# A change to a kernel

A Trainium2 kernel in Tile for eight cores. Each change is traced through the code before it is run; then its result is given, and at the end why.

## The inputs

From the reference program:

~~~python
kernel_name = 'mk_xattn_ffn_d1_seqx_r4_a539ad'
_drawn_inputs = setup_float32
def setup_float32(seed: int=0):
    np.random.seed(seed)
    _w = jnp.asarray
    def _rec_inputs():
        import jax
        import jax.numpy as jnp
        _rk = jax.random.key(0)
        x = 0.0003765 + 1 * jax.random.normal(jax.random.fold_in(_rk, 1), (8, 256, 512), jnp.float32)
        _lenS = 256 - jax.random.randint(jax.random.fold_in(_rk, 7), (8,), 0, max(1, 256 // 4) + 1, jnp.int32)
        _lenS2 = 256 - jax.random.randint(jax.random.fold_in(_rk, 8), (8,), 0, max(1, 256 // 4) + 1, jnp.int32)
        _ctx_2048P = jax.random.normal(jax.random.fold_in(_rk, 11), (8, 16, 512), jnp.float32)
        _ctx_2048c = jax.random.dirichlet(jax.random.fold_in(_rk, 511), 0.3 * jnp.ones((16,), jnp.float32), (8, 256))
        _ctx_2048t = jnp.einsum('bsk,bkd->bsd', _ctx_2048c, _ctx_2048P)
        _ctx_2048t = _ctx_2048t * jax.lax.rsqrt(jnp.mean(jnp.square(_ctx_2048t)) + 1e-12) * 0.953939
        ctx_2048 = -0.000292821 + 1.00034 * (_ctx_2048t + 0.3 * jax.random.normal(jax.random.fold_in(_rk, 611), (8, 256, 512), jnp.float32))
        return (x, ctx_2048)
    x, ctx_2048 = _rec_inputs()
    def _L0_xattn_setup():
        import jax, jax.numpy as jnp
        import numpy as np
        key = jax.random.key(0)
        k1, k2, k3, k4, k5 = jax.random.split(key, 5)
        B, D_MODEL, L = (2, 256, 512)
        HEAD_DIM = 8
        H = D_MODEL // HEAD_DIM
        return {'k': jax.random.normal(k1, (B, D_MODEL, L), dtype=jnp.float32), 'v': jax.random.normal(k2, (B, D_MODEL, L), dtype=jnp.float32), 'q': jax.random.normal(k3, (B, D_MODEL, L), dtype=jnp.float32), 'ssm_kernel': jax.random.normal(k4, (H, L), dtype=jnp.float32), 'D': jax.random.normal(k5, (H,), dtype=jnp.float32), 'head_dim': HEAD_DIM}
    _L0_xattn_all = _L0_xattn_setup()
    _L0_xattn_in = {k: v for k, v in _L0_xattn_all.items() if k in ('ssm_kernel', 'D')}
    del _L0_xattn_all
    def _L0_ffn_setup():
        import jax, jax.numpy as jnp
        import numpy as np
        HIDDEN = 512
        INTER = 2048
        BATCH, LOCAL_SEQ = (2, 1024)
        key = jax.random.key(0)
        k1, k2, k3 = jax.random.split(key, 3)
        h_shard = jax.random.normal(k1, (BATCH, LOCAL_SEQ, HIDDEN), dtype=jnp.float32)
        w_gate_up = jax.random.normal(k2, (2 * INTER, HIDDEN), dtype=jnp.float32) * 0.02
        w_down = jax.random.normal(k3, (HIDDEN, INTER), dtype=jnp.float32) * 0.02
        return {'h_shard': h_shard, 'w_gate_up': w_gate_up, 'w_down': w_down}
    _L0_ffn_all = _L0_ffn_setup()
    _L0_ffn_in = {k: v for k, v in _L0_ffn_all.items() if k in ('w_gate_up', 'w_down')}
    del _L0_ffn_all
    return {'x': x, 'ctx_2048': ctx_2048, 'L0_xattn_ssm_kernel': _L0_xattn_in['ssm_kernel'], 'L0_xattn_D': _L0_xattn_in['D'], 'L0_ffn_w_gate_up': _L0_ffn_in['w_gate_up'], 'L0_ffn_w_down': _L0_ffn_in['w_down']}
def setup_float32(seed=0):
    import zlib
    import numpy as np
    out = dict(_drawn_inputs(seed))
    spreads = {}
    factors = {'L0_ffn_w_gate_up': 8.0, 'L0_ffn_w_down': 8.0}
    for name, (base, spread) in spreads.items():
        noise = np.random.default_rng([zlib.crc32(name.encode()), seed]).standard_normal(out[name].shape)
        drawn = base * np.exp(spread * noise) if base else spread * noise
        out[name] = jnp.asarray(drawn.astype(out[name].dtype))
    for name, factor in factors.items():
        out[name] = (out[name] * factor).astype(out[name].dtype)
    return out
def setup_inputs():
    return {k: jnp.asarray(v).astype(jnp.bfloat16) for k, v in setup_float32(0).items()}
~~~

## The kernel

This version passes the check below.

~~~python
import concourse.bass as bass
from concourse import mybir
from concourse.masks import make_identity
BF16 = mybir.dt.bfloat16
F32 = mybir.dt.float32
ALU = mybir.AluOpType
ACTF = mybir.ActivationFunctionType
EPS = 1e-5
GROUPS = [list(range(8))]
def input_shard_spec():
    ax = ("core_a", "core_b", "hbm")
    return {
        "x": (None, ax, None),
        "ctx_2048": (None, ax, None),
        "L0_xattn_ssm_kernel": (ax, None),
        "L0_xattn_D": (ax,),
        "L0_ffn_w_gate_up": (ax, None),
        "L0_ffn_w_down": (None, ax),
    }
def raw(ap, offset, dims):
    return bass.AP(tensor=ap.tensor, offset=ap.offset + offset, ap=[list(ap.ap[0])] + dims)
def kernel(tc, ins, outs):
    nc = tc.nc
    out = outs[0]
    x = ins["x"][:, :, :].rearrange("(t b) q l -> t q b l", t=2)
    ctx = ins["ctx_2048"][:, :, :].rearrange("(t b) q l -> t q b l", t=2)
    sk, dd = ins["L0_xattn_ssm_kernel"], ins["L0_xattn_D"]
    wgu = ins["L0_ffn_w_gate_up"][:, :].rearrange("(c p) h -> c p h", p=128)
    wd = ins["L0_ffn_w_down"][:, :].rearrange("(c p) i -> p c i", p=128)
    E = mybir.EngineType
    with tc.manual_schedule(engines={E.PE, E.Activation, E.DVE, E.Pool, E.SP}), tc.sbuf_pool(name="sbuf", bufs=1) as sb, tc.psum_pool(name="psum", bufs=1) as ps, \
            tc.tile_pool(name="dram", bufs=1, space=bass.MemoryType.DRAM) as dr:
        def tile(name, shape, dt=BF16, **kw):
            return sb.tile(shape, dt, name=name, **kw)
        def bank(name, shape, dt, tag, bufs):
            return ps.tile(shape, dt, name=name, tag=tag, bufs=bufs)
        ident = tile("ident", [128, 128])
        ctx_sb = [tile(f"ctx{t}", [128, 512]) for t in range(2)]
        x_sb = [tile(f"x{t}", [128, 512]) for t in range(2)]
        wg_sb = [tile(f"wg{c}", [128, 512]) for c in range(4)]
        wd_sb = tile("wd_sb", [128, 4, 256])
        d_bc = tile("d_bc", [128, 4])
        zero = tile("zero", [128, 512])
        pad = dr.tile([4, 256], BF16, name="pad")
        toepA = tile("toepA", [128, 4, 384])
        toep0 = tile("toep0", [128, 4, 128])
        mhalf = tile("mhalf", [128, 1], F32)
        scr = tile("scr", [128, 1])
        z4 = tile("z4", [4, 128])
        nc.vector.memset(z4[:], 0.0)
        nc.vector.memset(zero[:], 0.0)
        nc.scalar.dma_start(out=pad[:, 0:128], in_=z4[:])
        nc.sync.dma_start(out=ctx_sb[0][:], in_=ctx[0])
        nc.sync.dma_start(out=pad[:, 128:256], in_=sk[:, 0:128])
        nc.sync.dma_start(out=x_sb[0][:], in_=x[0])
        ska = sk[:]
        nc.sync.dma_start(out=toepA[:], in_=bass.AP(tensor=ska.tensor, offset=ska.offset + 1,
                                                    ap=[[1, 128], [512, 4], [1, 384]]))
        nc.sync.dma_start(out=wg_sb[0][:], in_=wgu[0])
        pa = pad[:]
        nc.sync.dma_start(out=toep0[:], in_=bass.AP(tensor=pa.tensor, offset=pa.offset + 1,
                                                    ap=[[1, 128], [256, 4], [1, 128]]))
        nc.sync.dma_start(out=ctx_sb[1][:], in_=ctx[1])
        nc.sync.dma_start(out=wg_sb[1][:], in_=wgu[1])
        nc.sync.dma_start(out=x_sb[1][:], in_=x[1])
        for c in range(2, 4):
            nc.sync.dma_start(out=wg_sb[c][:], in_=wgu[c])
        nc.sync.dma_start(out=wd_sb[:], in_=wd)
        nc.scalar.activation(scr[:], zero[:, 0:1], ACTF.Silu)
        make_identity(nc, ident[:])
        nc.gpsimd.memset(mhalf[:], -0.5)
        nc.gpsimd.dma_start(out=d_bc[:], in_=bass.AP(tensor=dd[:].tensor, offset=dd[:].offset, ap=[[0, 128], [1, 4]]))
        wp = bank("wp", [128, 512], F32, "yp", 3)
        for _ in range(6):
            nc.tensor.matmul(wp[:], zero[:, 0:128], zero[:], start=True, stop=True)
        wgT = [tile(f"wgT{c}", [128, 4, 128]) for c in range(4)]
        wdT = tile("wdT", [128, 2, 512])
        wgA = [tile(f"wgA{c}", [128, 8, 512]) for c in range(4)]
        wdA = tile("wdA", [128, 8, 1024])
        cols = [(0, 0, 512), (1, 0, 256), (1, 256, 256)]
        every = [tile(f"every{k}", [128, 8, n]) for k, (_, _, n) in enumerate(cols)]
        fin = [tile(f"fin{k}", [128, n]) for k, (_, _, n) in enumerate(cols)]
        k2 = [tile(f"k2_{t}", [128, 16, 64]) for t in range(2)]
        q2 = [tile(f"q2_{t}", [128, 16, 64]) for t in range(2)]
        kv = [tile(f"kv_{t}", [128, 16, 144]) for t in range(2)]
        x2 = [tile(f"x2_{t}", [128, 512], F32) for t in range(2)]
        xnT = [tile(f"xnT_{t}", [128, 4, 128]) for t in range(2)]
        hT = [tile(f"hT_{t}", [128, 16, 128]) for t in range(2)]
        with tc.collective(replica_groups=GROUPS, sems=8,
                           shared_outs=[a[:] for a in wgA] + [wdA[:]] + [e[:] for e in every]) as cc:
            def broadcast(k, dst, src):
                inc = cc.remote_dma_broadcast_einops(dst, src, remote_sem=cc.sems[k], repeat="R p f -> S p R f")
                cc.wait_inc(cc.sems[k], inc, acquire=[dst])
            def transpose4(src):
                pt = bank("pt", [128, 4, 128], BF16, "mix", 3)
                for b in range(4):
                    nc.tensor.transpose(pt[:, b, :], src(b), ident[:])
                return pt
            def rstd(stats, tag):
                mv = tile(f"mv{tag}", [128, 2], F32)
                ve = tile(f"ve{tag}", [128, 1], F32)
                rs = tile(f"rs{tag}", [128, 1], F32)
                nc.vector.bn_aggr(out=mv[:], in_=stats)
                nc.vector.tensor_scalar(out=ve[:], in0=mv[:, 1:2], scalar1=EPS, scalar2=None, op0=ALU.add)
                nc.gpsimd.tensor_tensor(out=rs[:], in0=ve[:], in1=mhalf[:], op=ALU.pow)
                return mv, rs
            V, A, G = nc.vector, nc.scalar, nc.gpsimd
            S = {}
            def k_rev(t, eng):
                S["cr", t] = tile(f"cr{t}", [128, 4, 128])
                eng.tensor_copy(out=S["cr", t][:], in_=raw(ctx_sb[t][:], 127, [[128, 4], [-1, 128]]))
            def k_tr(t):
                pt = transpose4(lambda b: S["cr", t][:, b, :])
                S["k", t] = pt[:].rearrange("p a (h e) -> p (a h) e", h=4)
            def k_main(t):
                V.tensor_copy(out=k2[t][:, :, 0:32], in_=S["k", t])
            def k_dup(t):
                A.copy(out=k2[t][:, :, 32:48], in_=S["k", t][:, :, 0:16])
            def k_sq(t):
                A.activation(kv[t][:, :, 0:32], k2[t][:, :, 0:32], ACTF.Square)
            def k_mul(t, d, eng):
                n = 32 if d < 4 else 16
                eng.tensor_mul(out=kv[t][:, :, d * 32:d * 32 + n], in0=k2[t][:, :, 0:n], in1=k2[t][:, :, d * 4:d * 4 + n])
            def q_stats(t):
                st = tile(f"sta{t}", [128, 6], F32)
                V.bn_stats(out=st[:], in_=x_sb[t][:])
                S["q", t] = rstd(st[:], f"a{t}")
            def q_norm(t):
                mv, rs = S["q", t]
                S["qn", t] = tile(f"qn{t}", [128, 512])
                V.tensor_scalar(out=S["qn", t][:], in0=x_sb[t][:], scalar1=mv[:, 0:1], scalar2=rs[:],
                                op0=ALU.subtract, op1=ALU.mult)
            def q_tr(t):
                pt = transpose4(lambda b: S["qn", t][:, b * 128:(b + 1) * 128])
                S["qt", t] = pt[:].rearrange("p a (h e) -> p (a h) e", h=4)
            def q_copy(t, half, copy):
                copy(out=q2[t][:, :, half * 32:half * 32 + 32], in_=S["qt", t])
            def w_tr(c):
                S["w", c] = transpose4(lambda b: wg_sb[c][:, b * 128:(b + 1) * 128])
            def w_send(c):
                A.copy(out=wgT[c][:], in_=S["w", c][:])
                broadcast(c, wgA[c][:], wgT[c][:].rearrange("p a b -> p (a b)"))
            def wd_tr(i):
                S["wd", i] = transpose4(lambda b: wd_sb[:, b, i * 128:(i + 1) * 128])
            def wd_copy(i):
                A.copy(out=wdT[:, i], in_=S["wd", i][:].rearrange("p a b -> p (a b)"))
            def wd_send():
                broadcast(4, wdA[:], wdT[:].rearrange("p a b -> p (a b)"))
            def toep_diag():
                dI = tile("dI", [128, 4, 128])
                d3 = raw(d_bc[:], 0, [[1, 4], [0, 128]])
                V.tensor_mul(out=dI[:], in0=raw(ident[:], 127, [[0, 4], [-1, 128]]), in1=d3)
                S["dI"] = dI
            def toep_add():
                V.tensor_add(out=toep0[:], in0=toep0[:], in1=S["dI"][:])
            def conv(t, lb, part):
                if part != 1:
                    S["yp", t, lb] = []
                for hp in range(2):
                    if part != 1:
                        S["yp", t, lb].append(bank("yp", [128, 2, 144], F32, "yp", 3))
                    yp = S["yp", t, lb][hp]
                    for hh in range(2):
                        h = hp * 2 + hh
                        for s in range(lb + 1):
                            if (s == lb and part == 0) or (s < lb and part == 1):
                                continue
                            w = toep0[:, h, :] if s == lb else toepA[:, h, (lb - s - 1) * 128:(lb - s) * 128]
                            nc.tensor.matmul(yp[:, hh, :], w, kv[t][:, s * 4 + h, :], start=(hh == 0 and s == 0), stop=(s == lb),
                                             skip_group_check=True)
            def evac(t, lb):
                ys = tile("ys", [128, 4, 4, 48], tag="ys", bufs=3)
                y4 = tile("y4", [128, 4, 16], tag="y4", bufs=3)
                S["y", t, lb] = ys, y4
                for hp in range(2):
                    yp = S["yp", t, lb][hp]
                    hs = slice(2 * hp, 2 * hp + 2)
                    v = yp[:, :, 0:128].rearrange("p h (d e) -> p h d e", d=4)
                    A.copy(out=ys[:, hs, :, 16:48], in_=v)
                    A.copy(out=ys[:, hs, 1:4, 4:16], in_=v[:, :, 1:4, 20:32])
                    A.copy(out=y4[:, hs, :], in_=yp[:, :, 128:144])
            def prod(t, lb):
                ys, y4 = S["y", t, lb]
                pr = tile("pr", [128, 8, 128], tag="pr", bufs=3)
                S["pr", t, lb] = pr
                q, y, z, p = q2[t][:, lb * 4:lb * 4 + 4, :], ys[:], y4[:], pr[:]
                V.tensor_mul(out=raw(p, 0, [[128, 4], [32, 4], [1, 32]]),
                             in0=raw(q, 32, [[-4, 4], [64, 4], [1, 32]]),
                             in1=raw(y, 16, [[44, 4], [192, 4], [1, 32]]))
                V.tensor_mul(out=raw(p, 640, [[128, 3], [32, 4], [1, 32]]),
                             in0=raw(q, 4, [[4, 3], [64, 4], [1, 32]]),
                             in1=raw(y, 64, [[48, 3], [192, 4], [1, 32]]))
                V.tensor_mul(out=raw(p, 512, [[32, 4], [16, 2], [1, 16]]),
                             in0=raw(q, 16, [[64, 4], [16, 2], [1, 16]]),
                             in1=raw(z, 0, [[16, 4], [0, 2], [1, 16]]))
            def acc_x(t, half):
                S["acc", t, half] = bank("acc", [128, 256], F32, "acc", 2)
                nc.tensor.matmul(S["acc", t, half][:], ident[:], x_sb[t][:, half * 256:(half + 1) * 256],
                                 start=True, stop=False, skip_group_check=True)
            def red(t, lb):
                acc, col = S["acc", t, lb // 2], (lb % 2) * 128
                for m in range(8):
                    nc.tensor.matmul(acc[:, col:col + 128], S["pr", t, lb][:, m, :], ident[:], start=False,
                                     stop=(m == 7), skip_group_check=True)
            def n_stats(t, half):
                if ("st", t) not in S:
                    S["st", t] = tile(f"stb{t}", [128, 2, 6], F32)
                V.bn_stats(out=S["st", t][:, half, :], in_=S["acc", t, half][:])
            def n_rstd(t):
                S["n", t] = rstd(S["st", t][:], f"b{t}")
            def n_norm(t):
                mv, rs = S["n", t]
                nm = tile(f"nm{t}", [128, 1], F32)
                xn = tile(f"xn{t}", [128, 512])
                S["xn", t] = xn
                V.scalar_tensor_tensor(out=nm[:], in0=mv[:, 0:1], scalar=-1.0, in1=rs[:], op0=ALU.mult, op1=ALU.mult)
                A.activation(xn[:, 256:512], S["acc", t, 1][:], ACTF.Identity, bias=nm[:], scale=rs[:])
                V.tensor_scalar(out=xn[:, 0:256], in0=S["acc", t, 0][:], scalar1=mv[:, 0:1], scalar2=rs[:],
                                op0=ALU.subtract, op1=ALU.mult)
            def n_tr(t):
                pt = transpose4(lambda b: S["xn", t][:, b * 128:(b + 1) * 128])
                A.copy(out=xnT[t][:, 0:2], in_=pt[:, 0:2])
                V.tensor_copy(out=xnT[t][:, 2:4], in_=pt[:, 2:4])
            def n_keep(t):
                for half in range(2):
                    A.copy(out=x2[t][:, half * 256:(half + 1) * 256], in_=S["acc", t, half][:])
            def gate_up(t, g):
                c, gp = g // 2, g % 2
                gu = bank("gu", [128, 2, 2, 128], F32, "mix", 3)
                for u in range(2):
                    for j in range(2):
                        for hb in range(4):
                            nc.tensor.matmul(gu[:, u, j, :], wgA[c][:, 2 * gp + j + 4 * u, hb * 128:(hb + 1) * 128],
                                             xnT[t][:, hb, :], start=(hb == 0), stop=(hb == 3))
                sg = tile("sg", [128, 2, 128], tag="sg", bufs=3)
                A.activation(sg[:], gu[:, 0], ACTF.Silu)
                s = c * 4 + gp * 2
                V.tensor_mul(out=hT[t][:, s:s + 2, :], in0=sg[:], in1=gu[:, 1])
            def down(k):
                t, lo, n = cols[k]
                dn = bank("dn", [128, n], F32, "acc", 2)
                for s in range(16):
                    ib = (s % 4) * 4 + s // 4
                    o = (ib % 2) * 512 + lo
                    nc.tensor.matmul(dn[:], hT[t][:, s, :], wdA[:, ib // 2, o:o + n], start=(s == 0), stop=(s == 15))
                V.tensor_add(out=fin[k][:], in0=dn[:], in1=x2[t][:, lo:lo + n])
                broadcast(5 + k, every[k][:], fin[k][:])
                dst = out[t * 4:t * 4 + 4, :, lo:lo + n].rearrange("b (r q) l -> q b r l", r=8)
                nc.sync.dma_start(out=dst, in_=every[k][:])
            k_rev(0, V)
            k_tr(0)
            k_main(0)
            k_dup(0)
            k_sq(0)
            k_mul(0, 4, G)
            q_stats(0)
            k_mul(0, 1, V)
            toep_diag()
            k_mul(0, 2, V)
            k_mul(0, 3, V)
            w_tr(0)
            conv(0, 3, 0)
            q_norm(0)
            w_send(0)
            toep_add()
            q_tr(0)
            conv(0, 3, 1)
            q_copy(0, 0, V.tensor_copy)
            q_copy(0, 1, V.tensor_copy)
            acc_x(0, 1)
            acc_x(0, 0)
            k_rev(1, G)
            evac(0, 3)
            conv(0, 2, 2)
            prod(0, 3)
            evac(0, 2)
            k_tr(1)
            conv(0, 1, 2)
            red(0, 3)
            k_main(1)
            prod(0, 2)
            evac(0, 1)
            conv(0, 0, 2)
            red(0, 2)
            prod(0, 1)
            k_mul(1, 4, G)
            n_stats(0, 1)
            evac(0, 0)
            k_dup(1)
            red(0, 1)
            w_tr(1)
            w_send(1)
            prod(0, 0)
            k_sq(1)
            red(0, 0)
            k_mul(1, 1, V)
            n_stats(0, 0)
            n_rstd(0)
            k_mul(1, 3, G)
            k_mul(1, 2, V)
            q_stats(1)
            n_norm(0)
            w_tr(2)
            n_tr(0)
            n_keep(0)
            w_send(2)
            gate_up(0, 0)
            w_tr(3)
            w_send(3)
            gate_up(0, 1)
            conv(1, 3, 2)
            evac(1, 3)
            q_norm(1)
            q_tr(1)
            q_copy(1, 0, A.copy)
            q_copy(1, 1, A.copy)
            acc_x(1, 1)
            acc_x(1, 0)
            gate_up(0, 2)
            prod(1, 3)
            conv(1, 2, 2)
            evac(1, 2)
            gate_up(0, 3)
            prod(1, 2)
            conv(1, 1, 2)
            evac(1, 1)
            red(1, 3)
            gate_up(0, 4)
            prod(1, 1)
            conv(1, 0, 2)
            evac(1, 0)
            red(1, 2)
            n_stats(1, 1)
            gate_up(0, 5)
            prod(1, 0)
            red(1, 1)
            red(1, 0)
            n_stats(1, 0)
            n_rstd(1)
            wd_tr(0)
            wd_copy(0)
            wd_tr(1)
            wd_copy(1)
            wd_send()
            gate_up(0, 6)
            n_norm(1)
            gate_up(0, 7)
            n_tr(1)
            n_keep(1)
            down(0)
            for g in range(8):
                gate_up(1, g)
            down(1)
            down(2)
~~~

## The check

Each version is built for the chip and then run in the instruction-level simulator with its race detector on. The run must end, and the outputs must be finite and agree with the reference within bounds. A version can fail by a data race, a semaphore race, a deadlock, NaN or inf, wrong values, a read of memory that it has not written, or a refusal by the build. The simulator fills memory that was never written with NaN and refuses most reads of bytes that still belong to an earlier tile. Tile gives a tile its slot at its first write; tiles of one tag take their slots in the order in which the code first writes them, while other ready work may be reordered; a deadlock over slots is found when the kernel is built.

## Change 1, to the kernel above

~~~diff
--- before.py
+++ after.py
@@ -47,32 +47,32 @@
         mhalf = tile("mhalf", [128, 1], F32)
         scr = tile("scr", [128, 1])
         z4 = tile("z4", [4, 128])
-        nc.vector.memset(z4[:], 0.0)
+        nc.gpsimd.memset(z4[:], 0.0)
         nc.vector.memset(zero[:], 0.0)
-        nc.scalar.dma_start(out=pad[:, 0:128], in_=z4[:])
+        ska, pa = sk[:], pad[:]
         nc.sync.dma_start(out=ctx_sb[0][:], in_=ctx[0])
         nc.sync.dma_start(out=pad[:, 128:256], in_=sk[:, 0:128])
         nc.sync.dma_start(out=x_sb[0][:], in_=x[0])
-        ska = sk[:]
+        nc.sync.dma_start(out=wg_sb[0][:], in_=wgu[0])
         nc.sync.dma_start(out=toepA[:], in_=bass.AP(tensor=ska.tensor, offset=ska.offset + 1,
                                                     ap=[[1, 128], [512, 4], [1, 384]]))
-        nc.sync.dma_start(out=wg_sb[0][:], in_=wgu[0])
-        pa = pad[:]
-        nc.sync.dma_start(out=toep0[:], in_=bass.AP(tensor=pa.tensor, offset=pa.offset + 1,
-                                                    ap=[[1, 128], [256, 4], [1, 128]]))
+        nc.gpsimd.dma_start(out=pad[:, 0:128], in_=z4[:])
+        make_identity(nc, ident[:])
+        nc.gpsimd.dma_start(out=d_bc[:], in_=bass.AP(tensor=dd[:].tensor, offset=dd[:].offset, ap=[[0, 128], [1, 4]]))
+        nc.gpsimd.memset(mhalf[:], -0.5)
+        nc.scalar.activation(scr[:], zero[:, 0:1], ACTF.Silu)
+        nc.scalar.dma_start(out=toep0[:], in_=bass.AP(tensor=pa.tensor, offset=pa.offset + 1,
+                                                      ap=[[1, 128], [256, 4], [1, 128]]))
+        nc.sync.dma_start(out=wg_sb[1][:], in_=wgu[1])
         nc.sync.dma_start(out=ctx_sb[1][:], in_=ctx[1])
-        nc.sync.dma_start(out=wg_sb[1][:], in_=wgu[1])
-        nc.sync.dma_start(out=x_sb[1][:], in_=x[1])
         for c in range(2, 4):
             nc.sync.dma_start(out=wg_sb[c][:], in_=wgu[c])
+        nc.sync.dma_start(out=x_sb[1][:], in_=x[1])
         nc.sync.dma_start(out=wd_sb[:], in_=wd)
-        nc.scalar.activation(scr[:], zero[:, 0:1], ACTF.Silu)
-        make_identity(nc, ident[:])
-        nc.gpsimd.memset(mhalf[:], -0.5)
-        nc.gpsimd.dma_start(out=d_bc[:], in_=bass.AP(tensor=dd[:].tensor, offset=dd[:].offset, ap=[[0, 128], [1, 4]]))
         wp = bank("wp", [128, 512], F32, "yp", 3)
-        for _ in range(6):
-            nc.tensor.matmul(wp[:], zero[:, 0:128], zero[:], start=True, stop=True)
+        def warm(n, cols=512):
+            for _ in range(n):
+                nc.tensor.matmul(wp[:, 0:cols], zero[:, 0:128], zero[:, 0:cols], start=True, stop=True)
         wgT = [tile(f"wgT{c}", [128, 4, 128]) for c in range(4)]
         wdT = tile("wdT", [128, 2, 512])
         wgA = [tile(f"wgA{c}", [128, 8, 512]) for c in range(4)]
@@ -137,19 +137,19 @@
                 copy(out=q2[t][:, :, half * 32:half * 32 + 32], in_=S["qt", t])
             def w_tr(c):
                 S["w", c] = transpose4(lambda b: wg_sb[c][:, b * 128:(b + 1) * 128])
-            def w_send(c):
-                A.copy(out=wgT[c][:], in_=S["w", c][:])
+            def w_send(c, copy):
+                copy(out=wgT[c][:], in_=S["w", c][:])
                 broadcast(c, wgA[c][:], wgT[c][:].rearrange("p a b -> p (a b)"))
             def wd_tr(i):
                 S["wd", i] = transpose4(lambda b: wd_sb[:, b, i * 128:(i + 1) * 128])
-            def wd_copy(i):
-                A.copy(out=wdT[:, i], in_=S["wd", i][:].rearrange("p a b -> p (a b)"))
+            def wd_copy(i, copy):
+                copy(out=wdT[:, i], in_=S["wd", i][:].rearrange("p a b -> p (a b)"))
             def wd_send():
                 broadcast(4, wdA[:], wdT[:].rearrange("p a b -> p (a b)"))
             def toep_diag():
                 dI = tile("dI", [128, 4, 128])
                 d3 = raw(d_bc[:], 0, [[1, 4], [0, 128]])
-                V.tensor_mul(out=dI[:], in0=raw(ident[:], 127, [[0, 4], [-1, 128]]), in1=d3)
+                G.tensor_mul(out=dI[:], in0=raw(ident[:], 127, [[0, 4], [-1, 128]]), in1=d3)
                 S["dI"] = dI
             def toep_add():
                 V.tensor_add(out=toep0[:], in0=toep0[:], in1=S["dI"][:])
@@ -169,30 +169,32 @@
                             nc.tensor.matmul(yp[:, hh, :], w, kv[t][:, s * 4 + h, :], start=(hh == 0 and s == 0), stop=(s == lb),
                                              skip_group_check=True)
             def evac(t, lb):
-                ys = tile("ys", [128, 4, 4, 48], tag="ys", bufs=3)
-                y4 = tile("y4", [128, 4, 16], tag="y4", bufs=3)
-                S["y", t, lb] = ys, y4
+                ys = tile("ys", [128, 4, 4, 48], tag="ys", bufs=4)
+                S["y", t, lb] = ys
                 for hp in range(2):
                     yp = S["yp", t, lb][hp]
                     hs = slice(2 * hp, 2 * hp + 2)
                     v = yp[:, :, 0:128].rearrange("p h (d e) -> p h d e", d=4)
                     A.copy(out=ys[:, hs, :, 16:48], in_=v)
                     A.copy(out=ys[:, hs, 1:4, 4:16], in_=v[:, :, 1:4, 20:32])
-                    A.copy(out=y4[:, hs, :], in_=yp[:, :, 128:144])
+            def prod4(t, lb):
+                pr = tile("pr", [128, 8, 128], tag="pr", bufs=5)
+                S["pr", t, lb] = pr
+                q = q2[t][:, lb * 4:lb * 4 + 4, :]
+                for hp in range(2):
+                    V.tensor_mul(out=raw(pr[:], 512 + hp * 64, [[32, 2], [16, 2], [1, 16]]),
+                                 in0=raw(q, hp * 128 + 16, [[64, 2], [16, 2], [1, 16]]),
+                                 in1=raw(S["yp", t, lb][hp][:], 128, [[144, 2], [0, 2], [1, 16]]))
             def prod(t, lb):
-                ys, y4 = S["y", t, lb]
-                pr = tile("pr", [128, 8, 128], tag="pr", bufs=3)
-                S["pr", t, lb] = pr
-                q, y, z, p = q2[t][:, lb * 4:lb * 4 + 4, :], ys[:], y4[:], pr[:]
+                ys = S["y", t, lb]
+                pr = S["pr", t, lb]
+                q, y, p = q2[t][:, lb * 4:lb * 4 + 4, :], ys[:], pr[:]
                 V.tensor_mul(out=raw(p, 0, [[128, 4], [32, 4], [1, 32]]),
                              in0=raw(q, 32, [[-4, 4], [64, 4], [1, 32]]),
                              in1=raw(y, 16, [[44, 4], [192, 4], [1, 32]]))
                 V.tensor_mul(out=raw(p, 640, [[128, 3], [32, 4], [1, 32]]),
                              in0=raw(q, 4, [[4, 3], [64, 4], [1, 32]]),
                              in1=raw(y, 64, [[48, 3], [192, 4], [1, 32]]))
-                V.tensor_mul(out=raw(p, 512, [[32, 4], [16, 2], [1, 16]]),
-                             in0=raw(q, 16, [[64, 4], [16, 2], [1, 16]]),
-                             in1=raw(z, 0, [[16, 4], [0, 2], [1, 16]]))
             def acc_x(t, half):
                 S["acc", t, half] = bank("acc", [128, 256], F32, "acc", 2)
                 nc.tensor.matmul(S["acc", t, half][:], ident[:], x_sb[t][:, half * 256:(half + 1) * 256],
@@ -247,108 +249,120 @@
                 broadcast(5 + k, every[k][:], fin[k][:])
                 dst = out[t * 4:t * 4 + 4, :, lo:lo + n].rearrange("b (r q) l -> q b r l", r=8)
                 nc.sync.dma_start(out=dst, in_=every[k][:])
+            VC, AC, GC = V.tensor_copy, A.copy, G.tensor_copy
+            warm(5)
             k_rev(0, V)
             k_tr(0)
+            q_stats(0)
+            toep_diag()
             k_main(0)
             k_dup(0)
+            warm(4)
+            k_mul(0, 4, G)
             k_sq(0)
-            k_mul(0, 4, G)
-            q_stats(0)
-            k_mul(0, 1, V)
-            toep_diag()
-            k_mul(0, 2, V)
-            k_mul(0, 3, V)
+            for d in (1, 2, 3):
+                k_mul(0, d, V)
             w_tr(0)
+            w_send(0, AC)
             conv(0, 3, 0)
             q_norm(0)
-            w_send(0)
+            w_tr(1)
+            w_send(1, AC)
+            q_tr(0)
             toep_add()
-            q_tr(0)
             conv(0, 3, 1)
-            q_copy(0, 0, V.tensor_copy)
-            q_copy(0, 1, V.tensor_copy)
+            q_copy(0, 0, VC)
+            q_copy(0, 1, VC)
+            k_rev(1, G)
+            w_tr(2)
+            w_send(2, AC)
+            k_tr(1)
+            evac(0, 3)
             acc_x(0, 1)
             acc_x(0, 0)
-            k_rev(1, G)
-            evac(0, 3)
             conv(0, 2, 2)
+            k_main(1)
+            prod4(0, 3)
             prod(0, 3)
             evac(0, 2)
-            k_tr(1)
             conv(0, 1, 2)
-            red(0, 3)
-            k_main(1)
+            k_dup(1)
+            prod4(0, 2)
             prod(0, 2)
             evac(0, 1)
+            red(0, 3)
             conv(0, 0, 2)
+            prod4(0, 1)
+            prod(0, 1)
             red(0, 2)
-            prod(0, 1)
+            evac(0, 0)
+            n_stats(0, 1)
             k_mul(1, 4, G)
-            n_stats(0, 1)
-            evac(0, 0)
-            k_dup(1)
+            w_tr(3)
+            prod4(0, 0)
+            k_sq(1)
+            prod(0, 0)
             red(0, 1)
-            w_tr(1)
-            w_send(1)
-            prod(0, 0)
-            k_sq(1)
+            k_mul(1, 1, V)
+            k_mul(1, 3, G)
+            k_mul(1, 2, V)
             red(0, 0)
-            k_mul(1, 1, V)
             n_stats(0, 0)
             n_rstd(0)
-            k_mul(1, 3, G)
-            k_mul(1, 2, V)
+            w_send(3, AC)
             q_stats(1)
+            conv(1, 3, 2)
             n_norm(0)
-            w_tr(2)
+            evac(1, 3)
             n_tr(0)
             n_keep(0)
-            w_send(2)
+            q_norm(1)
+            conv(1, 2, 2)
+            q_tr(1)
+            q_copy(1, 0, VC)
+            q_copy(1, 1, VC)
             gate_up(0, 0)
-            w_tr(3)
-            w_send(3)
-            gate_up(0, 1)
-            conv(1, 3, 2)
-            evac(1, 3)
-            q_norm(1)
-            q_tr(1)
-            q_copy(1, 0, A.copy)
-            q_copy(1, 1, A.copy)
             acc_x(1, 1)
             acc_x(1, 0)
+            evac(1, 2)
+            prod4(1, 3)
+            prod(1, 3)
+            conv(1, 1, 2)
+            prod4(1, 2)
+            gate_up(0, 1)
+            evac(1, 1)
+            prod(1, 2)
+            conv(1, 0, 2)
+            red(1, 3)
+            wd_tr(0)
+            wd_copy(0, AC)
+            prod4(1, 1)
+            prod(1, 1)
             gate_up(0, 2)
-            prod(1, 3)
-            conv(1, 2, 2)
-            evac(1, 2)
-            gate_up(0, 3)
-            prod(1, 2)
-            conv(1, 1, 2)
-            evac(1, 1)
-            red(1, 3)
-            gate_up(0, 4)
-            prod(1, 1)
-            conv(1, 0, 2)
             evac(1, 0)
             red(1, 2)
             n_stats(1, 1)
-            gate_up(0, 5)
+            wd_tr(1)
+            wd_copy(1, AC)
+            wd_send()
+            prod4(1, 0)
             prod(1, 0)
+            gate_up(0, 3)
             red(1, 1)
             red(1, 0)
+            gate_up(0, 4)
             n_stats(1, 0)
             n_rstd(1)
-            wd_tr(0)
-            wd_copy(0)
-            wd_tr(1)
-            wd_copy(1)
-            wd_send()
+            gate_up(0, 5)
+            n_norm(1)
             gate_up(0, 6)
-            n_norm(1)
-            gate_up(0, 7)
             n_tr(1)
             n_keep(1)
+            gate_up(0, 7)
+            for g in range(4):
+                gate_up(1, g)
             down(0)
-            for g in range(8):
+            for g in range(4, 8):
                 gate_up(1, g)
             down(1)
             down(2)
~~~

### Trace

1. The diff, in order.
 - Setup: the `z4` memset moves to Pool. The `pad[:, 0:128]` write goes from the ACT queue to the Pool queue, and the `toep0` load from SP to ACT. The SP loads are reordered.
 - `warm(n, cols)` replaces the six matmuls into `wp` (tag "yp", 3 slots).
 - `w_send` and `wd_copy` take a `copy` argument, and `toep_diag` moves to Pool.
 - `evac`: `y4` and its copy go, and `ys` bufs goes 3→4.
 - `prod4` is new: it first-writes `pr` (bufs 3→5) and reads `S["yp", t, lb]` in PSUM. `prod` keeps its other two multiplies.
 - Main sequence: `w_tr`/`w_send`, `conv`, `q_tr`, `prod4`, `gate_up` and `down` are interleaved anew.

2. Who writes `toep0`'s source before it is read? `pad[:, 0:128]` comes from Pool after Pool's `memset(z4)`, and `pad[:, 128:256]` from SP. Both are issued in code before `nc.scalar.dma_start(out=toep0[:]...)`. `pad` is a pool tile, so Tile tracks the read after write and makes the ACT queue wait on both DMAs. `ska, pa` are defined above their use. The Silu reads `zero`, still memset on Vector. This closes.

3. Is `toep_diag` legal on Pool? `ident`, `d_bc` and `dI` are all SBUF. The Trainium skill's PSUM page bars GpSimd only from PSUM operands. `raw(ident[:], 127, [[0, 4], [-1, 128]])` runs from element 127 down to 0, inside the row. `k_rev(1, G)` reads `ctx_sb`, also SBUF. Legal.

4. `prod4` operands: one input, `q`, is in SBUF and the other, `yp`, is in PSUM, so a single PSUM tensor input. `raw(yp, 128, [[144, 2], [0, 2], [1, 16]])` touches 128..143 and 272..287 of 288. The old form copied the same 16 columns per head into `y4`. Output offset `512 + hp * 64` with [32,2],[16,2] covers 512..575, then 576..639; the old pattern covered 512..639. `q` at `hp * 128 + 16` with step 64 gives heads 0,1, then 2,3. All of `pr` 0..1023 is still written: 0..511, 512..639, 640..1023. Values hold.

5. PSUM budget: yp 3, mix 3, acc 2 make 8 banks, unchanged. What did change is the life of a "yp" tile. Before, it ended at `evac` on ACT; now it ends only after `prod4` on Vector has also read it, and `prod4` needs `q2[t]`. With `tc.manual_schedule(engines={E.PE, ...})` naming all five engines, each engine runs in the code's order, so the slots can be counted along the PE stream.

6. "yp", first pass. `wp` takes slot 0; its last write is `warm(4)`, before any conv, so it is then free. conv(0,3,0) writes 03a in slot 1 and 03b in slot 2; part 1 reuses them without `start`. conv(0,2,2) writes 02a in slot 0, and 02b needs 03a freed. That takes evac(0,3) on ACT and prod4(0,3) on Vector. Does prod4(0,3) depend on anything behind conv(0,2,2) on PE? It needs q_copy(0, ·), from q_tr(0), which PE issued before conv(0,3,1). Ahead of it on Vector stands k_main(1), from k_tr(1), also earlier on PE. evac(0,3) follows w_send(2), from w_tr(2), earlier again. No cycle.

7. Middle trips. conv(0,1,2): 01a takes 03b's slot and 01b takes 02a's after evac(0,2) and prod4(0,2). Vector reaches the latter after prod(0,3), which needs only evac(0,3). conv(0,0,2): 00b needs 01a, so evac(0,1) and prod4(0,1), with nothing later on PE. conv(1,3,2): 13a takes 01b's slot and 13b takes 00a's, after prod4(0,0). That one sits behind n_stats(0,1), which needs red(0,3) and red(0,2), both earlier on PE. kv[1] comes from k_sq, k_mul 1 and 2, and Pool's 3 and 4, none waiting on later PE work. Clean this far.

8. conv(1,2,2). Slots now: 13a, 13b, and 00b's slot, which goes to 12a. The loop `for hp in range(2)` then makes 12b, whose first matmul needs a fourth tile: one of 13a, 13b or 12a must be freed. Could `evac(1, 3)` free 13a? ACT runs it after n_norm(0)'s activation, which is available; but `prod4(1, 3)` must also read 13a and 13b. When does that run?

9. `prod4(1, 3)` reads `q2[1]`, written by `q_copy(1, 0, VC)` and `q_copy(1, 1, VC)`, which read `S["qt", 1]` from `q_tr(1)`. The code order is `q_norm(1)`, `conv(1, 2, 2)`, `q_tr(1)`, `q_copy(1, 0, VC)`, `q_copy(1, 1, VC)`, `gate_up(0, 0)`, ..., `prod4(1, 3)`. So `q_tr(1)` is on PE behind 12b's matmuls. 12b waits for 13a's release, that waits for prod4(1,3), that for q_copy(1), that for q_tr(1), and that for PE to pass 12b: a cycle. gate_up(0,0)'s multiply, ahead of prod4(1,3) on Vector, adds a second edge to PE work behind 12b.

10. Does a different slot choice break it? 12a's release needs prod4(1,2), later still on Vector. 13b needs the same prod4(1,3). All 00 and 01 tiles are already freed and their three slots re-used. No fourth slot exists at `bufs` 3. In the old order conv(1,2,2) came after q_tr(1), and the tile ended at evac(1,3), so neither edge was there.

11. Could `q_tr(1)` be moved ahead of 12b? Its tag is "mix", so tag order alone would not forbid it. PE is in the manual_schedule set, though, which points to PE's written order being kept; the builder's code is not printed.

12. Other places, briefly. "acc": acc_x(1, ·) follows n_keep(0), so both slots are freed. `pr` with 5: the sixth, (1,2), needs red(0,3), issued long before. `ys` with 4: the fifth, (1,3), needs prod(0,3), done. "mix": q_tr(0) is fourth and takes k_tr(0)'s slot after k_main(0) and k_dup(0). `down(0)` needs wdA, sent by `wd_send()` earlier. The broadcasts keep order 0..4, then 5..7, on their own semaphores.

13. Weighing: operands, values and setup hold. The one fault is the "yp" cycle at conv(1,2,2) hp 1, which follows from three slots and the written PE and Vector orders on every schedule that keeps PE in order. The forecast is a deadlock over slots, likely found when the kernel is built; the remaining doubt is whether PE work may be moved past the stalled matmul.

Verdict before the run: it deadlocks (chance of passing: 8 in 100).

### Result

The version deadlocked.

~~~text
concourse.bass_interp.DeadlockException: Deadlock detected!
Tile yp_452 (needed by I-453, InstMatmult from kernel.py::169) is waiting for a slot of tag 'yp' (without tag= or offset=, a tile's tag is its name) of pool 'psum' (bufs=3); all of that tag's slots are held by yp_406, yp_415, yp_445.
If the tiles on a line above must be live at the same time, raise bufs= for their tag or give some of them another tag.
Core 0, ins I-454, InstMatmult from kernel.py::169 deadlocked waiting for instruction I-453, InstMatmult from kernel.py::169 to start in instruction I-454
Core 0, ins I-455, InstMatmult from kernel.py::169 deadlocked waiting for instruction I-454, InstMatmult from kernel.py::169 to start in instruction I-455
Core 0, ins I-460, InstMatmult from kernel.py::97 deadlocked waiting for instruction I-458, InstMatmult from kernel.py::169 to start in instruction I-460
Core 0, ins I-461, InstMatmult from kernel.py::97 deadlocked waiting for instruction I-460, InstMatmult from kernel.py::97 to start in instruction I-461
Core 0, ins I-462, InstMatmult from kernel.py::97 deadlocked waiting for instruction I-461, InstMatmult from kernels/tile_own_fa47f
~~~

## Trying a fix

Steps 8 and 9 found it: yp_452, needed by I-453, is 12b of conv(1,2,2); yp_406, yp_415, yp_445 are 13a, 13b, 12a; I-460 and I-461, line 97, are q_tr(1)'s transposes queued behind. conv(1,2,2) must follow both q_tr(1) and gate_up(0,0) on PE.

~~~diff
--- before.py
+++ after.py
@@ -318,9 +318,9 @@
             n_keep(0)
             q_norm(1)
-            conv(1, 2, 2)
             q_tr(1)
             q_copy(1, 0, VC)
             q_copy(1, 1, VC)
             gate_up(0, 0)
+            conv(1, 2, 2)
             acc_x(1, 1)
             acc_x(1, 0)
~~~

Before 12b, PE has now issued all that prod4(1,3) and the Vector work ahead of it need, so 13a can be freed. 11b then needs prod4(1,2), and 10b needs prod4(1,1); the latter's preceding gate_up(0,1) is already before conv(1,0,2) on PE. The three slots of "mix", two of "acc", five of pr and four of ys also recount without a cycle. The remaining risk is a fault elsewhere that the deadlock hid, which seems small. Chance of passing: 90 in 100.

The patched version passed the check.

The patched version passed, so the order conv(1,2,2) after q_tr(1) and gate_up(0,0) cures the fault; no slot was added (not run on a chip). It gives up issuing conv(1,2,2) ahead of those two. The need to follow gate_up(0,0) comes from the printed Vector order, in which its multiply stands ahead of `prod4(1, 3)`. Were `prod4(1, 3)` written before `gate_up(0, 0)`, conv(1,2,2) would need to follow only q_tr(1).

## Why change 1 failed

The rule comes from the kernel's code and the message: the "yp" slot of a conv tile frees only after the tile's last reader, and each conv call but `conv(0, 3, 1)`, which reuses its tiles, takes two of the three slots. Before the change two things protected these lines: the tile's life ended at `evac` on ACT, and `q_tr(1)` stood before `conv(1, 2, 2)`. The build stops while the instructions are being ordered, so no program exists and nothing reaches a chip.

The trace in hindsight. The forecast was right. Steps 8 to 10 decided it. Step 11 rested on builder behaviour not printed, that PE keeps its written order under `tc.manual_schedule`; the message bears that order out for these matmuls and the transposes behind them. Step 7's earlier trips agree with it, as the build got as far as yp_452. The value and setup conclusions of steps 2 to 4 were not tested by the failing version; the patched version keeps those lines and passed.

To carry over. When a change adds a later reader to a rotating PSUM tile in a manually scheduled kernel, list everything that reader needs, including the work written ahead of it on its own engine, and check that none of it stands, on the writing engine, behind the matmul that waits for the slot.
